# A change to a kernel

A Trainium2 kernel in Tile for eight cores. Each change is traced through the code before it is run; then its result is given, and at the end why.

## The inputs

From the reference program:

~~~python
kernel_name = 'mk_adaln_ffn_d1_seqx_r4_18b7fc'
~~~

The reference program's inputs, by name, type and shape, before any split over the cores:

~~~text
x: bfloat16 [64, 64, 1024]
cond_128: bfloat16 [64, 128]
L0_cond_W0: bfloat16 [128, 128]
L0_cond_b0: bfloat16 [128]
L0_cond_W1: bfloat16 [128, 128]
L0_cond_b1: bfloat16 [128]
L0_cond_W2: bfloat16 [128, 8]
L0_cond_b2: bfloat16 [8]
L0_cond_weight: bfloat16 [8, 64, 64, 1]
L0_cond_bias_k: bfloat16 [8, 64]
L0_ffn_w_gate: bfloat16 [2752, 1024]
L0_ffn_w_up: bfloat16 [2752, 1024]
L0_ffn_w_down: bfloat16 [1024, 2752]
~~~

## The kernel

This version passes the check below.

~~~python
import concourse.bass as bass
import concourse.tile as tile
from concourse import mybir
from concourse.libnrt import PhysicalAddress, get_dma_mask_from_physical, logical_to_physical_core_id
BF = mybir.dt.bfloat16
F32 = mybir.dt.float32
U16 = mybir.dt.uint16
OP = mybir.AluOpType
AF = mybir.ActivationFunctionType
AX = mybir.AxisListType
ET = mybir.EngineType
PS = bass.MemoryType.PSUM
GROUPS = [list(range(8))]
I_DIM = 2752
NEL = I_DIM * 1024
EPS = 1e-5
KB = 1024
def input_shard_spec():
    eight = ("core_a", "core_b", "hbm")
    return {
        "x": (eight, None),
        "cond_128": (eight, None),
        "L0_ffn_w_gate": (eight, None),
        "L0_ffn_w_up": (eight, None),
        "L0_ffn_w_down": (eight, None),
    }
def kernel(tc: tile.TileContext, ins: dict, outs: list) -> None:
    nc = tc.nc
    out = outs[0]
    x, cond = ins["x"], ins["cond_128"]
    w_gate, w_up, w_down = ins["L0_ffn_w_gate"], ins["L0_ffn_w_up"], ins["L0_ffn_w_down"]
    with (
        tc.tile_pool(name="keep", bufs=1) as keep,
        tc.tile_pool(name="big", bufs=1) as big,
        tc.tile_pool(name="psgu", bufs=2, space=PS) as psgu,
        tc.tile_pool(name="pstr", bufs=3, space=PS) as pstr,
        tc.tile_pool(name="pssm", bufs=1, space=PS) as pssm,
        tc.tile_pool(name="dram", bufs=1, space=bass.MemoryType.DRAM) as dram,
    ):
        hT = keep.tile([128, 8, 512], BF, name="hT")
        inter = keep.tile([128, 22, 512], BF, name="inter")
        x_sb = keep.tile([128, 4, 1024], BF, name="x_sb")
        stA = [keep.tile([128, 2, 8, 128], BF, name=f"stA{t}") for t in range(2)]
        stR = keep.tile([128, 2, 8, 88], BF, name="stR")
        stD = keep.tile([128, 22, 128], BF, name="stD")
        identb = keep.tile([128, 128], BF, name="identb")
        thr = keep.tile([128, 4], F32, name="thr")
        thrd = keep.tile([128, 2], F32, name="thrd")
        scal = keep.tile([128, 4], F32, name="scal")
        sumg_all = keep.tile([1, 8, 4], F32, name="sumg_all")
        sumd_all = keep.tile([1, 8, 2], F32, name="sumd_all")
        OFF_D = 64 * KB + 22528
        Ag = big.tile([128, 8, 1, 8, 128], BF, name="Ag", offset=0)
        Au = big.tile([128, 8, 1, 8, 128], BF, name="Au", offset=16 * KB)
        A1 = big.tile([128, 8, 2, 8, 128], BF, name="A1", offset=32 * KB)
        R1 = big.tile([128, 8, 2, 8, 88], BF, name="R1", offset=64 * KB)
        off = OFF_D
        def early(shape, dt, name):
            nonlocal off
            t = big.tile(shape, dt, name=name, offset=off)
            n = 1
            for s in shape[1:]:
                n *= s
            n *= 4 if dt == F32 else 2
            off += (n + 31) // 32 * 32
            return t
        natD = early([128, I_DIM], BF, "natD")
        natDr = early([128, 704], BF, "natDr")
        abd = early([128, I_DIM], BF, "abd")
        ta = early([128, 1024], BF, "ta")
        tb = early([128, 1024], BF, "tb")
        cst = early([128, 2], F32, "cst")
        crow = early([1, 128], F32, "crow")
        accd = early([128, 4], F32, "accd")
        sumd_mine = early([1, 2], F32, "sumd_mine")
        natG = early([128, 2, 1024], BF, "natG")
        natU = early([128, 2, 1024], BF, "natU")
        rstG = early([88, 1024], BF, "rstG")
        rstU = early([88, 1024], BF, "rstU")
        cT = early([128, 8], BF, "cT")
        condn = early([8, 128], BF, "condn")
        W0b = early([128, 128], BF, "W0b")
        W1b = early([128, 128], BF, "W1b")
        W2b = early([128, 8], BF, "W2b")
        bcol = early([128, 2], BF, "bcol")
        b2b = early([1, 8], BF, "b2b")
        wk = early([128, 4, 64], BF, "wk")
        bk = early([128, 4], BF, "bk")
        bkB = early([128, 4, 128], BF, "bkB")
        identf = early([128, 128], F32, "identf")
        id2 = early([128, 64], F32, "id2")
        oneb = early([128, 1], BF, "oneb")
        epsv = early([1, 4], F32, "epsv")
        ones1 = early([1, 8], F32, "ones1")
        row0 = early([128, 128], BF, "row0")
        awb = early([128, 2, 4, 64], BF, "awb")
        warm = early([128, 512], BF, "warm")
        acc = early([128, 2], F32, "acc")
        ab = [early([128, 1024], BF, f"ab{i}") for i in range(6)]
        sum_mine = early([1, 4], F32, "sum_mine")
        gel = early([1, 8], F32, "gel")
        OFF_W = 108 * KB
        Tt = big.tile([128, 4, 4, 256], BF, name="Tt", offset=OFF_W)
        Sb = [big.tile([128, 4, 4, 128], BF, name=f"Sb{i}", offset=OFF_W + 8 * KB + 4 * KB * i) for i in range(3)]
        Fb = [
            [big.tile([128, 256], F32, name=f"F{i}{v}", offset=OFF_W + 20 * KB + 4 * KB * i + KB * v) for v in range(4)]
            for i in range(2)
        ]
        def allgather(cc, k, dst, src, pat):
            inc = cc.remote_dma_broadcast_einops(dst[:], src[:], remote_sem=cc.sems[k], repeat=pat)
            cc.wait_inc(cc.sems[k], inc, acquire=[dst[:]])
        def quant(ap, n, th, nth):
            nc.vector.tensor_scalar(out=ta[:, 0:n], in0=ap, scalar1=nth, scalar2=-1.0, op0=OP.is_lt, op1=OP.mult)
            nc.vector.tensor_scalar(out=tb[:, 0:n], in0=ap, scalar1=th, scalar2=None, op0=OP.is_gt)
            nc.vector.tensor_tensor(out=ap, in0=ta[:, 0:n], in1=tb[:, 0:n], op=OP.add)
        def transposes(blocks, pt=None):
            if pt is None:
                pt = pstr.tile([128, 1024], BF, name="tr")
            o = 0
            for ap, kk, wd in blocks:
                nc.tensor.transpose(pt[0:wd, o : o + kk], ap, identb[0:kk, 0:kk])
                o += kk
            return pt
        def own_transposes(nat, t):
            return transposes([(nat[:, t, k * 128 : k * 128 + 128], 128, 128) for k in range(8)])
        def rest_transposes(j):
            rst = rstU if j else rstG
            return transposes(
                [(rst[:, k * 128 : k * 128 + 128], 88, 128) for k in range(8)],
                psgu.tile([128, 1024], BF, name="pu" if j else "pg"),
            )
        nab = 0
        def absb(src, p, n, dst=None):
            nonlocal nab
            if dst is None:
                dst = ab[nab]
                nab += 1
            nc.vector.tensor_scalar(
                out=dst[0:p, 0:n].bitcast(U16), in0=src.bitcast(U16), scalar1=0x7FFF, scalar2=None, op0=OP.bitwise_and
            )
            return dst
        def colsum(out_ap, src, p, n, first, last):
            cs = [(o, min(128, n - o)) for o in range(0, n, 128)]
            cs.insert(1, cs.pop())
            for i, (o, w) in enumerate(cs):
                nc.tensor.matmul(
                    out_ap[0:w],
                    lhsT=src[0:p, o : o + w],
                    rhs=oneb[0:p, :],
                    start=first and i == 0,
                    stop=last and i == len(cs) - 1,
                )
        eng_man = {ET.PE, ET.DVE, ET.Activation, ET.SP, ET.Pool}
        with (
            tc.manual_schedule(engines=eng_man),
            tc.collective(
                replica_groups=GROUPS, shared_outs=[sumg_all[:], Ag[:], Au[:], A1[:], R1[:], sumd_all[:]], sems=6
            ) as cc,
        ):
            def col(ap):
                return ap.rearrange("(p o) -> p o", o=1)
            nc.vector.memset(ones1[:], 1.0)
            nc.vector.memset(warm[:], 0.0)
            nc.scalar.dma_start(out=condn[:], in_=cond[:, :])
            nc.sync.dma_start(out=W0b[:], in_=ins["L0_cond_W0"][:, :])
            nc.scalar.activation(out=gel[:], in_=ones1[:], func=AF.Gelu)
            nc.scalar.dma_start(out=bcol[:, 0:1], in_=col(ins["L0_cond_b0"][:]))
            nc.sync.dma_start(out=natG[:], in_=w_gate[0:256, :].rearrange("(t p) h -> p t h", p=128))
            nc.scalar.dma_start(out=bcol[:, 1:2], in_=col(ins["L0_cond_b1"][:]))
            nc.sync.dma_start(out=W1b[:], in_=ins["L0_cond_W1"][:, :])
            nc.scalar.dma_start(out=rstG[:], in_=w_gate[256:344, :])
            nc.sync.dma_start(out=b2b[:], in_=ins["L0_cond_b2"][:].rearrange("(o k) -> o k", o=1))
            nc.sync.dma_start(out=natU[:], in_=w_up[0:256, :].rearrange("(t p) h -> p t h", p=128))
            nc.sync.dma_start(out=rstU[:], in_=w_up[256:344, :])
            xsrc = x[:, :, :].rearrange("b i h -> (b i) h").rearrange("(m p) h -> p m h", p=128)
            for q in range(2):
                nc.sync.dma_start(out=x_sb[:, :, q * 512 : q * 512 + 512], in_=xsrc[:, :, q * 512 : q * 512 + 512])
            nc.gpsimd.memset(identf[:], 0.0)
            nc.gpsimd.affine_select(
                out=identf[:], in_=identf[:], compare_op=OP.not_equal, fill=1.0, base=0, pattern=[[-1, 128]], channel_multiplier=1
            )
            nc.gpsimd.dma_start(out=W2b[:], in_=ins["L0_cond_W2"][:, :])
            wsrc = ins["L0_cond_weight"][:, :, :, :].rearrange("k o i u -> (k o) (i u)").rearrange("(c p) i -> p c i", p=128)
            nc.gpsimd.dma_start(out=wk[:], in_=wsrc)
            nc.gpsimd.dma_start(
                out=bk[:], in_=ins["L0_cond_bias_k"][:, :].rearrange("k o -> (k o)").rearrange("(c p) -> p c", p=128)
            )
            pid_dve = nc.vector.partition_id()
            nc.vector.memset(oneb[:], 1.0)
            nc.vector.memset(cst[:, 0:1], 1.0)
            nc.vector.memset(cst[:, 1:2], -1.0)
            nc.vector.memset(crow[:], 0.5 / NEL)
            nc.vector.memset(epsv[0:1, 0:2], EPS * NEL / 8)
            nc.vector.memset(epsv[0:1, 2:4], -EPS * NEL / 8)
            nc.vector.memset(row0[:], 0.0)
            nc.vector.memset(row0[0:1, :], 1.0)
            nc.vector.memset(awb[:], 0.0)
            nc.vector.tensor_copy(out=identb[:], in_=identf[:])
            pid_pe = nc.tensor.partition_id()
            pwm = psgu.tile([128, 512], F32, name="pg")
            def busy(n, w=512):
                for _ in range(n):
                    nc.tensor.matmul(pwm[:, 0:w], lhsT=warm[:, 0:128], rhs=warm[:, 0:w], start=True, stop=True)
            W1 = early([128, 128], F32, "W1")
            W2 = early([128, 8], F32, "W2")
            bc = early([128, 2], F32, "bc")
            b2 = early([1, 8], F32, "b2")
            nc.gpsimd.tensor_copy(out=bc[:, 0:1], in_=bcol[:, 0:1])
            nc.gpsimd.tensor_copy(out=W1[:], in_=W1b[:])
            nc.gpsimd.tensor_copy(out=bc[:, 1:2], in_=bcol[:, 1:2])
            nc.gpsimd.tensor_copy(out=W2[:], in_=W2b[:])
            nc.gpsimd.tensor_copy(out=b2[:], in_=b2b[:])
            busy(4)
            pc = pssm.tile([128, 8], BF, name="sm")
            nc.tensor.transpose(pc[:], condn[:], identb[0:8, 0:8])
            nc.vector.tensor_copy(out=cT[:], in_=pc[:])
            nc.vector.tensor_add(out=id2[:], in0=identf[:, 0:64], in1=identf[:, 64:128])
            busy(1, 256)
            p0 = pssm.tile([128, 8], F32, name="sm")
            nc.tensor.matmul(p0[:], lhsT=W0b[:], rhs=cT[:], start=True, stop=True)
            h1 = early([128, 8], F32, "h1")
            nc.scalar.activation(out=h1[:], in_=p0[:], func=AF.Gelu, bias=bc[:, 0:1])
            busy(3)
            aG0 = absb(natG[:, 0, :], 128, 1024)
            aG1 = absb(natG[:, 1, :], 128, 1024)
            ptg0 = own_transposes(natG, 0)
            p1 = pssm.tile([128, 8], F32, name="sm")
            nc.tensor.matmul(p1[:], lhsT=W1[:], rhs=h1[:], start=True, stop=True)
            h2 = early([128, 8], F32, "h2")
            nc.scalar.activation(out=h2[:], in_=p1[:], func=AF.Gelu, bias=bc[:, 1:2])
            aGr = absb(rstG[:], 88, 1024)
            busy(2, 384)
            p2 = pssm.tile([8, 8], F32, name="sm")
            nc.tensor.matmul(p2[:], lhsT=h2[:], rhs=W2[:], start=True, stop=False)
            nc.tensor.matmul(p2[:], lhsT=ones1[:], rhs=b2[:], start=False, stop=True)
            nmx = early([8, 1], F32, "nmx")
            nc.vector.tensor_reduce(out=nmx[:], in_=p2[:], axis=AX.X, op=OP.max, negate=True)
            ex = early([8, 8], F32, "ex")
            sm = early([8, 1], F32, "sme")
            nc.scalar.activation(out=ex[:], in_=p2[:], func=AF.Exp, bias=nmx[:], accum_out=sm[:])
            nc.scalar.copy(out=stA[0][:, 0, :, :], in_=ptg0[:].rearrange("p (a b) -> p a b", a=8))
            pq = psgu.tile([128, 2], F32, name="pu")
            colsum(pq[:, 0:1], aG0, 128, 1024, True, False)
            colsum(pq[:, 0:1], aG1, 128, 1024, False, False)
            colsum(pq[:, 0:1], aGr, 88, 1024, False, True)
            ptg1 = own_transposes(natG, 1)
            busy(2)
            aU0 = absb(natU[:, 0, :], 128, 1024)
            aU1 = absb(natU[:, 1, :], 128, 1024)
            rs = early([8, 1], F32, "rs")
            nc.vector.reciprocal(out=rs[:], in_=sm[:])
            att = early([8, 8], BF, "att")
            nc.vector.tensor_scalar(out=att[:], in0=ex[:], scalar1=rs[:], scalar2=None, op0=OP.mult)
            attb = early([128, 4, 8], F32, "attb")
            pa = pssm.tile([128, 4, 8], F32, name="sm")
            for c in range(4):
                for u in range(2):
                    nc.tensor.matmul(
                        pa[64 * u : 64 * u + 64, c, :],
                        lhsT=att[:, 2 * c + u : 2 * c + u + 1].broadcast_to([8, 64]),
                        rhs=identb[0:8, 0:8],
                        start=True,
                        stop=True,
                    )
            aUr = absb(rstU[:], 88, 1024)
            nc.vector.tensor_copy(out=attb[:], in_=pa[:])
            Rc = early([128, 4, 8, 64], BF, "Rc")
            def rc(eng, c, b0=0):
                eng.tensor_tensor(
                    out=Rc[:, c, b0:8, :],
                    in0=id2[:].unsqueeze(1).broadcast_to([128, 8 - b0, 64]),
                    in1=attb[:, c, b0:8].unsqueeze(2).broadcast_to([128, 8 - b0, 64]),
                    op=OP.mult,
                )
            def rc_act(bb):
                nc.scalar.activation(out=Rc[:, 3, bb, :], in_=id2[:], func=AF.Copy, scale=attb[:, 3, bb : bb + 1])
            colsum(pq[:, 1:2], aU0, 128, 1024, True, False)
            colsum(pq[:, 1:2], aU1, 128, 1024, False, False)
            colsum(pq[:, 1:2], aUr, 88, 1024, False, True)
            rc_act(0)
            rc_act(1)
            nc.scalar.copy(out=acc[:], in_=pq[:])
            rc_act(2)
            ptu0 = own_transposes(natU, 0)
            ps = pssm.tile([1, 4], F32, name="sm")
            for i in range(2):
                two = slice(2 * i, 2 * i + 2)
                nc.tensor.matmul(ps[0:1, two], lhsT=ones1[0:1, 0:1], rhs=epsv[:, two], start=True, stop=False)
                nc.tensor.matmul(ps[0:1, two], lhsT=cst[:, i : i + 1], rhs=acc[:], start=False, stop=True)
            nc.scalar.copy(out=sum_mine[:], in_=ps[:])
            rc_act(3)
            ptr = [rest_transposes(0)]
            nc.gpsimd.tensor_copy(out=bkB[:], in_=bk[:].unsqueeze(2).broadcast_to([128, 4, 128]))
            rc(nc.gpsimd, 2)
            rc(nc.vector, 0)
            allgather(cc, 0, sumg_all, sum_mine, "R p f -> S p R f")
            nc.gpsimd.dma_start(out=natD[:], in_=w_down[:, :])
            pid_pool = nc.gpsimd.partition_id()
            rc(nc.vector, 1)
            rc(nc.vector, 3, 4)
            nc.scalar.copy(out=stA[0][:, 1, :, :], in_=ptu0[:].rearrange("p (a b) -> p a b", a=8))
            pw = [psgu.tile([128, 4, 64], F32, name="pu"), pssm.tile([128, 4, 64], F32, name="sm")]
            pbB = psgu.tile([128, 512], F32, name="pg")
            order = (0, 2, 1, 3)
            for e in range(2):
                for i, c in enumerate(order):
                    nc.tensor.matmul(
                        pw[e][64 * e : 64 * e + 64, :, :],
                        lhsT=wk[:, c, :],
                        rhs=Rc[:, c, :, :].rearrange("p (m e) o -> p m e o", e=2)[:, :, e, :],
                        start=i == 0,
                        stop=i == 3,
                    )
            for i, c in enumerate(order):
                nc.tensor.matmul(
                    pbB[:], lhsT=bkB[:, c, :], rhs=Rc[:, c, :, :].rearrange("p a b -> p (a b)"), start=i == 0, stop=i == 3
                )
            agbB = early([128, 512], BF, "agbB")
            nc.scalar.copy(out=awb[0:64, 0, :, :], in_=pw[0][0:64, :, :])
            nc.vector.tensor_copy(out=awb[64:128, 1, :, :], in_=pw[1][64:128, :, :])
            nc.scalar.copy(out=stR[:, 0, :, :], in_=ptr[0][:, 0:704].rearrange("p (a b) -> p a b", a=8))
            nc.scalar.copy(out=agbB[:], in_=pbB[:])
            def own_quant(t, j, k0=0, k1=8):
                ap = stA[t][:, j, k0:k1, :].rearrange("p a b -> p (a b)")
                quant(ap, (k1 - k0) * 128, thr[:, j : j + 1], thr[:, 2 + j : 3 + j])
            phs = {}
            def hmat(k):
                phs[k] = psgu.tile([128, 512], F32, name="pg" if k % 2 else "pu")
                for m in range(4):
                    nc.tensor.matmul(
                        phs[k][:, m * 128 : m * 128 + 128],
                        lhsT=x_sb[:, m, k * 128 : k * 128 + 128],
                        rhs=awb[:, :, m, :],
                        start=m == 0,
                        stop=m == 3 and k in (1, 2),
                    )
            def hbias(k):
                if k in (1, 2):
                    nc.vector.tensor_tensor(out=hT[:, k, :], in0=phs[k][:], in1=agbB[:], op=OP.add)
                else:
                    nc.tensor.matmul(phs[k][:], lhsT=row0[:], rhs=agbB[:], start=False, stop=True)
                    nc.scalar.copy(out=hT[:, k, :], in_=phs[k][:])
            for k in range(4):
                hmat(k)
            for k in (0, 1, 3, 2):
                hbias(k)
            psb = pssm.tile([128, 32], F32, name="sm")
            nc.tensor.matmul(psb[:], lhsT=crow[:], rhs=sumg_all[:].rearrange("p r f -> p (r f)"), start=True, stop=True)
            nc.vector.tensor_reduce(out=thr[:], in_=psb[:].rearrange("p (r f) -> p f r", f=4), axis=AX.X, op=OP.add)
            for k in range(4, 8):
                hmat(k)
                hbias(k)
            ptu1 = own_transposes(natU, 1)
            ptr.append(rest_transposes(1))
            nc.scalar.copy(out=stA[1][:, 0, :, :], in_=ptg1[:].rearrange("p (a b) -> p a b", a=8))
            nc.scalar.copy(out=stR[:, 1, :, :], in_=ptr[1][:, 0:704].rearrange("p (a b) -> p a b", a=8))
            own_quant(0, 0, 0, 4)
            own_quant(0, 0, 4, 8)
            nc.scalar.copy(out=stA[1][:, 1, :, :], in_=ptu1[:].rearrange("p (a b) -> p a b", a=8))
            allgather(cc, 1, Ag, stA[0][:, 0:1, :, :], "R p a b c -> S p R a b c")
            own_quant(0, 1)
            allgather(cc, 2, Au, stA[0][:, 1:2, :, :], "R p a b c -> S p R a b c")
            nc.vector.memset(stD[64:128, 21, :], 0.0)
            for j in range(2):
                own_quant(1, j)
            allgather(cc, 3, A1, stA[1], "R p a b c -> S p R a b c")
            hTf = [hT[:, k, :] for k in range(8)]
            def gate(lg):
                pg = psgu.tile([128, 512], F32, name="pg")
                for k in range(8):
                    nc.tensor.matmul(pg[:], lhsT=lg(k), rhs=hTf[k], start=k == 0, stop=k == 7)
                gs = keep.tile([128, 512], BF, name="gs", bufs=2)
                nc.scalar.copy(out=gs[:], in_=pg[:])
                return gs
            def up(dst, lu, gs):
                pu = psgu.tile([128, 512], F32, name="pu")
                for k in range(8):
                    nc.tensor.matmul(pu[:], lhsT=lu(k), rhs=hTf[k], start=k == 0, stop=k == 7)
                nc.vector.tensor_tensor(out=dst, in0=pu[:], in1=gs[:], op=OP.mult)
            def pair(dst, lg, lu):
                up(dst, lu, gate(lg))
            def idst(j, t):
                sv = nc.vector.snap((pid_dve + j) % 8)
                return inter[:, bass.ds(sv * 2 + t, 1), :].rearrange("p a b -> p (a b)")
            T1, T2, T3, T4 = (Tt[:, i, :, :] for i in range(4))
            B11, B12 = (hT[:, 0:4, n * 256 : n * 256 + 256] for n in range(2))
            B21, B22 = (hT[:, 4:8, n * 256 : n * 256 + 256] for n in range(2))
            sub = lambda eng, o, x0, x1: eng.tensor_tensor(out=o, in0=x0, in1=x1, op=OP.subtract)
            sub(nc.vector, T1, B12, B11)
            sub(nc.vector, T2, B22, T1)
            sub(nc.vector, T3, B22, B12)
            sub(nc.vector, T4, B21, T2)
            pair(idst(0, 0), lambda k: stA[0][:, 0, k, :], lambda k: stA[0][:, 1, k, :])
            own1 = gate(lambda k: stA[1][:, 0, k, :])
            def rest_quant(j):
                quant(stR[:, j, :, :].rearrange("p a b -> p (a b)"), 704, thr[:, j : j + 1], thr[:, 2 + j : 3 + j])
                if j:
                    allgather(cc, 4, R1, stR, "R p a b c -> S p R a b c")
            def down_transposes(g):
                cs = range(g * 8, min(g * 8 + 8, 22))
                pt = pstr.tile([128, 8, 128], BF, name="tr")
                for c in cs:
                    if c < 16:
                        o = 344 * (c // 2) + 128 * (c % 2)
                        src = natD[:, o : o + 128]
                    else:
                        src = natDr[:, (c - 16) * 128 : min((c - 15) * 128, 704)]
                    wd = 128 if c < 21 else 64
                    nc.tensor.transpose(pt[0:wd, c - g * 8, :], src, identb[:])
                if g < 2:
                    nc.scalar.copy(out=stD[:, g * 8 : g * 8 + 8, :], in_=pt[:])
                else:
                    nc.scalar.copy(out=stD[:, 16:21, :], in_=pt[:, 0:5, :])
                    nc.scalar.copy(out=stD[0:64, 21, :], in_=pt[0:64, 5, :])
            def down_abs(i):
                cols = slice(i * 688, i * 688 + 688)
                nc.scalar.activation(out=abd[:, cols], in_=natD[:, cols], func=AF.Abs, accum_out=accd[:, i : i + 1])
            def down_exchange():
                psd = pssm.tile([1, 4], F32, name="sm")
                nc.tensor.matmul(psd[:], lhsT=cst[:, 0:1], rhs=accd[:], start=True, stop=True)
                nc.vector.tensor_reduce(out=sumd_mine[:, 1:2], in_=psd[:], axis=AX.X, op=OP.add)
                nc.vector.tensor_scalar(
                    out=sumd_mine[:, 0:1], in0=sumd_mine[:, 1:2], scalar1=EPS * NEL / 8, scalar2=None, op0=OP.add
                )
                nc.vector.tensor_scalar(
                    out=sumd_mine[:, 1:2], in0=sumd_mine[:, 0:1], scalar1=-1.0, scalar2=None, op0=OP.mult
                )
                allgather(cc, 5, sumd_all, sumd_mine, "R p f -> S p R f")
            def down_scale():
                psb2 = pssm.tile([128, 16], F32, name="sm")
                nc.tensor.matmul(
                    psb2[:], lhsT=crow[:], rhs=sumd_all[:].rearrange("p r f -> p (r f)"), start=True, stop=True
                )
                nc.vector.tensor_reduce(out=thrd[:], in_=psb2[:].rearrange("p (r f) -> p f r", f=2), axis=AX.X, op=OP.add)
            def down_quant(c0, c1):
                quant(stD[:, c0:c1, :].rearrange("p a b -> p (a b)"), (c1 - c0) * 128, thrd[:, 0:1], thrd[:, 1:2])
            def scales():
                ts = nc.vector.tensor_scalar
                ts(out=scal[:, 0:2], in0=thr[:, 0:2], scalar1=2.0, scalar2=-EPS, op0=OP.mult, op1=OP.add)
                ts(out=scal[:, 2:3], in0=thrd[:, 0:1], scalar1=2.0, scalar2=-EPS, op0=OP.mult, op1=OP.add)
                nc.vector.tensor_tensor(out=scal[:, 3:4], in0=scal[:, 0:1], in1=scal[:, 1:2], op=OP.mult)
                nc.vector.tensor_tensor(out=scal[:, 3:4], in0=scal[:, 3:4], in1=scal[:, 2:3], op=OP.mult)
            R2 = big.tile([128, 8, 1408], BF, name="R2", offset=0)
            def relayout(eng, k, j):
                cp = eng.copy if eng is nc.scalar else eng.tensor_copy
                if j == 0:
                    cp(out=R2[:, k, 0:704].rearrange("p (r i) -> p r i", r=8), in_=R1[:, :, 0, k, :])
                else:
                    cp(out=R2[:, k, 768:1384].rearrange("p (r i) -> p r i", r=7), in_=R1[:, 0:7, 1, k, :])
            def relayout_last():
                nc.scalar.copy(out=R2[:, :, 1384:1408], in_=R1[:, 7, 1, :, 0:24])
                nc.scalar.copy(out=R2[:, :, 704:768], in_=R1[:, 7, 1, :, 24:88])
            ids = {}
            def ident(eng, pid, j):
                if (eng, j) not in ids:
                    ids[eng, j] = eng.snap((pid + j) % 8)
                return ids[eng, j]
            class Task:
                def __init__(self, up_, blocks=None, r2=None, gt=None, dst=None):
                    self.up, self.blocks, self.r2, self.gt, self.dst = up_, blocks, r2, gt, dst
                def lw(self, i, k):
                    if self.r2 is not None:
                        return R2[:, k, self.r2 + 128 * i : self.r2 + 128 * i + 128]
                    buf, j, q = self.blocks[i]
                    sp = ident(nc.tensor, pid_pe, j)
                    return buf[:, bass.ds(sp, 1), q, k, :].rearrange("p a b -> p (a b)")
                def A(self, eng, pid, i, h):
                    if self.r2 is not None:
                        return R2[:, 4 * h : 4 * h + 4, self.r2 + 128 * i : self.r2 + 128 * i + 128]
                    buf, j, q = self.blocks[i]
                    sv = ident(eng, pid, j)
                    return buf[:, bass.ds(sv, 1), q, 4 * h : 4 * h + 4, :].rearrange("p a k b -> p (a k) b")
            tasks = []
            def add_pair(gb, ub, dst, at=None):
                gt = keep.tile([128, 2, 512], BF, name="gt", bufs=3) if False else None
                g = Task(False, *gb)
                u = Task(True, *ub, gt=g, dst=dst)
                return g, u
            def slot_dst(j, t):
                def f(eng, pid, c0, c1):
                    sv = ident(eng, pid, j)
                    return inter[:, bass.ds(sv * 2 + t, 1), c0:c1].rearrange("p a b -> p (a b)")
                return f
            def fix_dst(c):
                return lambda eng, pid, c0, c1: inter[:, c, c0:c1]
            prs = []
            for j in (1, 3, 5):
                prs.append(
                    add_pair(
                        ([(Ag, j, 0), (Ag, j + 1, 0)],), ([(Au, j, 0), (Au, j + 1, 0)],), (slot_dst(j, 0), slot_dst(j + 1, 0))
                    )
                )
            prs.append(add_pair(([(Ag, 7, 0), (A1, 7, 0)],), ([(Au, 7, 0), (A1, 7, 1)],), (slot_dst(7, 0), slot_dst(7, 1))))
            for j in (1, 3, 5):
                prs.append(
                    add_pair(
                        ([(A1, j, 0), (A1, j + 1, 0)],), ([(A1, j, 1), (A1, j + 1, 1)],), (slot_dst(j, 1), slot_dst(j + 1, 1))
                    )
                )
            for i in (0, 2):
                prs.append(add_pair((None, i * 128), (None, 768 + i * 128), (fix_dst(16 + i), fix_dst(17 + i))))
            g0, u0, g1, u1, g2, u2 = [t for p in prs[0:3] for t in p]
            tasks = [g0, g1, u0, g2, u1, u2] + [t for p in prs[3:] for t in p]
            def prep(n):
                if n >= len(tasks):
                    return
                t = tasks[n]
                S = t.S = Sb[n % 3]
                S1, S2, S3, S4 = (S[:, i, :, :] for i in range(4))
                v, g = (nc.vector, pid_dve), (nc.gpsimd, pid_pool)
                sub(nc.gpsimd, S3, t.A(*g, 0, 0), t.A(*g, 1, 0))
                nc.vector.tensor_tensor(out=S1, in0=t.A(*v, 1, 0), in1=t.A(*v, 1, 1), op=OP.add)
                sub(nc.vector, S2, S1, t.A(*v, 0, 0))
                sub(nc.vector, S4, t.A(*v, 0, 1), S2)
            rl = [(k, j) for k in range(8) for j in range(2)]
            sides = []
            def side():
                if sides:
                    relayout(nc.scalar, *sides.pop(0))
            def prod(ps, lw, rhs, start=False):
                for k in range(4):
                    nc.tensor.matmul(
                        ps[:], lhsT=lw(k), rhs=rhs[:, k, :], start=start and k == 0, stop=k == 3, skip_group_check=not start
                    )
            def finish(t):
                prod(t.b, lambda k: t.lw(1, 4 + k), T4)
                p1 = t.F[0]
                add = lambda o, x0, x1: nc.vector.tensor_tensor(out=o, in0=x0, in1=x1, op=OP.add)
                add(t.q[:, 1, 0:256], t.b[:], p1[:])
                if t.up:
                    nc.gpsimd.tensor_tensor(
                        out=t.dst[1](nc.gpsimd, pid_pool, 0, 512), in0=t.q[:, 1, :], in1=t.gt.q[:, 1, :], op=OP.mult
                    )
            def run(n):
                t = tasks[n]
                S = t.S
                sw = lambda i: lambda k: S[:, i, k, :]
                add = lambda o, x0, x1: nc.vector.tensor_tensor(out=o, in0=x0, in1=x1, op=OP.add)
                mul = lambda o, x0, x1: nc.vector.tensor_tensor(out=o, in0=x0, in1=x1, op=OP.mult)
                a = psgu.tile([128, 256], F32, name="pg")
                c = psgu.tile([128, 256], F32, name="pu")
                t.b = pstr.tile([128, 256], F32, name="tr")
                t.F = Fb[n % 2]
                t.q = keep.tile([128, 2, 512], BF, name="uq" if t.up else "gt", bufs=2 if t.up else 3)
                p1, p5, V, Q = t.F
                prod(a, lambda k: t.lw(0, k), B11, start=True)
                nc.scalar.copy(out=p1[:], in_=a[:])
                side()
                prod(t.b, sw(1), T2, start=True)
                add(V[:], t.b[:], p1[:])
                if n:
                    prep(n + 2)
                prod(c, sw(0), T1, start=True)
                nc.scalar.copy(out=p5[:], in_=c[:])
                side()
                nc.gpsimd.tensor_tensor(out=Q[:], in0=p1[:], in1=p5[:], op=OP.add)
                if n:
                    finish(tasks[n - 1])
                prod(a, lambda k: t.lw(0, 4 + k), B21)
                if t.up:
                    mul(t.dst[0](nc.vector, pid_dve, 0, 256), a[:], t.gt.q[:, 0, 0:256])
                else:
                    nc.scalar.copy(out=t.q[:, 0, 0:256], in_=a[:])
                prod(c, sw(3), B22)
                add(t.q[:, 0, 256:512], c[:], V[:])
                if t.up:
                    mul(t.dst[0](nc.vector, pid_dve, 256, 512), t.q[:, 0, 256:512], t.gt.q[:, 0, 256:512])
                side()
                side()
                prod(t.b, sw(2), T3)
                add(t.q[:, 1, 256:512], t.b[:], Q[:])
                if n == 0:
                    prep(2)
            nc.gpsimd.tensor_copy(
                out=natDr[:].rearrange("p (r i) -> p r i", r=8),
                in_=natD[:].rearrange("p (r i) -> p r i", r=8)[:, :, 256:344],
            )
            prep(0)
            up(idst(0, 1), lambda k: stA[1][:, 1, k, :], own1)
            prep(1)
            def step(n):
                run(n)
                if n in (1, 3):
                    rest_quant(n // 2)
                if n < 4:
                    down_abs(n)
                if 1 <= n < 4:
                    down_transposes(n - 1)
                if n == 4:
                    down_exchange()
                if n == 6:
                    down_scale()
                    scales()
                if 6 <= n < 12:
                    c = (0, 4, 8, 12, 16, 19, 22)
                    down_quant(c[n - 6], c[n - 5])
                if n == 7:
                    sides.extend(rl)
            for n in range(14):
                step(n)
            relayout_last()
        D = big.tile([128, 8, 22, 128], BF, name="D", offset=64 * KB)
        Sd = big.tile([128, 4, 11, 256], BF, name="Sd", offset=22 * KB)
        Td = [
            big.tile([128, 4, 11, 128], BF, name=f"Td{i}", offset=at * KB) for i, at in enumerate((44, 0, 116, 11))
        ]
        p1, p3, xv, xp = (big.tile([128, 512], F32, name=f"dn{i}", offset=(108 + 2 * i) * KB) for i in range(4))
        o = big.tile([128, 4, 1024], BF, name="o", offset=127 * KB + 512)
        dst = out[:, :, :].rearrange("b i h -> (b i) h").rearrange("(r m p) h -> m p r h", r=8, p=128)
        half = [(0, 256), (256, 256)]
        parts = [[(0, 512)], half]
        pieces = []
        for m in range(2):
            pieces.append((m, 0, 0, 512))
            for mm, n in ((m, 1), (m + 2, 1), (m + 2, 0)):
                pieces += [(mm, n, c0, w) for c0, w in parts[m]]
        allo = [dram.tile([128, 8, w], BF, name=f"allo{i}") for i, (_, _, _, w) in enumerate(pieces)]
        with (
            tc.manual_schedule(engines=eng_man),
            tc.collective(
                replica_groups=GROUPS, shared_outs=[D[:]] + [a[:] for a in allo], sems=1 + len(pieces)
            ) as cc,
        ):
            allgather(cc, 0, D, stD, "R p a b -> S p R a b")
            def down_S(c0, c1):
                S1, S2, S3, S4 = (Sd[:, i, c0:c1, :] for i in range(4))
                A11, A21 = (inter[:, c0:c1, i * 256 : i * 256 + 256] for i in range(2))
                A12, A22 = (inter[:, 11 + c0 : 11 + c1, i * 256 : i * 256 + 256] for i in range(2))
                nc.vector.tensor_tensor(out=S1, in0=A21, in1=A22, op=OP.add)
                sub(nc.vector, S2, S1, A11)
                sub(nc.vector, S3, A11, A21)
                sub(nc.vector, S4, A12, S2)
            nc.vector.memset(inter[64:128, 21, :], 0.0)
            for n in range(14, 18):
                run(n)
                if n in (15, 16):
                    down_S(2 * n - 30, 2 * n - 28)
                if n == 17:
                    down_S(4, 7)
            pg = psgu.tile([128, 512], F32, name="pg")
            for k in range(8):
                nc.tensor.matmul(pg[:], lhsT=R2[:, k, 512:640], rhs=hTf[k], start=k == 0, stop=k == 7)
            gs = keep.tile([128, 512], BF, name="gs", bufs=2)
            nc.scalar.copy(out=gs[:], in_=pg[:])
            finish(tasks[-1])
            B11, B12 = (D[:, 4 * n : 4 * n + 4, 0:11, :] for n in range(2))
            B21, B22 = (D[:, 4 * n : 4 * n + 4, 11:22, :] for n in range(2))
            T1, T2, T3, T4 = (t[:] for t in Td)
            for i in range(4):
                sub(nc.gpsimd, T3[:, i, :, :], B22[:, i, :, :], B12[:, i, :, :])
            up(inter[:, 20, :], lambda k: R2[:, k, 1280:1408], gs)
            pgu = psgu.tile([128, 512], F32, name="pg")
            for k in range(8):
                nc.tensor.matmul(pgu[:], lhsT=R2[:, k, 640:768], rhs=hTf[k], start=k == 0, stop=k == 7)
            gs = keep.tile([128, 512], BF, name="gs", bufs=2)
            nc.scalar.copy(out=gs[0:64, :], in_=pgu[64:128, :])
            down_S(7, 10)
            nc.vector.tensor_tensor(out=inter[0:64, 21, :], in0=pgu[0:64, :], in1=gs[0:64, :], op=OP.mult)
            down_S(10, 11)
            def dprod(ps, lw, rhs, c0, w, start=False):
                s0 = c0 // 128
                for c in range(11):
                    nc.tensor.matmul(
                        ps[:],
                        lhsT=lw(c),
                        rhs=rhs[:, s0 : s0 + w // 128, c, :],
                        start=start and c == 0,
                        stop=c == 10,
                        skip_group_check=not start,
                    )
            def scaled_add(x, y, out_):
                nc.vector.scalar_tensor_tensor(
                    out=out_, in0=x, scalar=scal[:, 3:4], in1=y, op0=OP.mult, op1=OP.add
                )
            sent = 0
            def send(ps, base):
                nonlocal sent
                m, n, c0, w = pieces[sent]
                cols = slice(n * 512 + c0, n * 512 + c0 + w)
                scaled_add(ps, base, o[:, m, cols])
                nc.scalar.dma_start(out=dst[m, :, 0, cols], in_=o[:, m, cols])
                send_to_rank0(tc, cc, cc.sems[1 + sent], allo[sent], o[:, m, cols], dst[m, :, 1:8, cols])
                sent += 1
            for m in range(2):
                rows = [slice(i * 256 + m * 128, i * 256 + m * 128 + 128) for i in range(2)]
                sl = slice(m * 128, m * 128 + 128)
                xs = lambda mm, n, c0, w: x_sb[:, mm, n * 512 + c0 : n * 512 + c0 + w]
                A = lambda i, h: lambda c: inter[:, 11 * h + c, rows[i]]
                S = lambda i: lambda c: Sd[:, i, c, sl]
                a = psgu.tile([128, 512], F32, name="pg")
                dprod(a, A(0, 0), B11, 0, 512, start=True)
                nc.scalar.copy(out=p1[:], in_=a[:])
                if m == 0:
                    for h in range(2):
                        two = slice(2 * h, 2 * h + 2)
                        sub(nc.vector, T1[:, two], B12[:, two], B11[:, two])
                cs, bs = [], []
                for c0, w in parts[m]:
                    f = slice(c0, c0 + w)
                    cs.append(psgu.tile([128, w], F32, name="pu"))
                    dprod(cs[-1], S(3), B22, c0, w, start=True)
                if m == 0:
                    sub(nc.vector, T2[:, 0:2], B22[:, 0:2], T1[:, 0:2])
                for (c0, w), c in zip(parts[m], cs):
                    f = slice(c0, c0 + w)
                    nc.vector.tensor_tensor(out=p3[:, f], in0=p1[:, f], in1=c[:], op=OP.subtract)
                if m == 0:
                    sub(nc.vector, T2[:, 2:4], B22[:, 2:4], T1[:, 2:4])
                scaled_add(p1[:], xs(m + 2, 0, 0, 512), xp[:])
                for c0, w in parts[m]:
                    f = slice(c0, c0 + w)
                    scaled_add(p3[:, f], xs(m + 2, 1, c0, w), p3[:, f])
                dprod(a, A(0, 1), B21, 0, 512)
                send(a[:], xs(m, 0, 0, 512))
                if m == 0:
                    for h in range(2):
                        two = slice(2 * h, 2 * h + 2)
                        sub(nc.vector, T4[:, two], B21[:, two], T2[:, two])
                for c0, w in parts[m]:
                    f = slice(c0, c0 + w)
                    bs.append(pstr.tile([128, w], F32, name="tr"))
                    dprod(bs[-1], S(1), T2, c0, w, start=True)
                    nc.vector.tensor_tensor(out=xv[:, f], in0=bs[-1][:], in1=p1[:, f], op=OP.add)
                    scaled_add(xv[:, f], xs(m, 1, c0, w), xv[:, f])
                for (c0, w), c in zip(parts[m], cs):
                    f = slice(c0, c0 + w)
                    dprod(c, S(0), T1, c0, w)
                    send(c[:], xv[:, f])
                    scaled_add(c[:], p3[:, f], p3[:, f])
                for (c0, w), b in zip(parts[m], bs):
                    dprod(b, S(2), T3, c0, w)
                    send(b[:], p3[:, c0 : c0 + w])
                for (c0, w), b in zip(parts[m], bs):
                    dprod(b, A(1, 1), T4, c0, w)
                    send(b[:], xp[:, c0 : c0 + w])
def send_to_rank0(tc, cc, sem, allo, src, dst):
    for arm in tc.SwitchCoreId([ET.Pool, ET.SP], n=256):
        node = arm.node_id_4 & 1
        base = arm.logical - arm.logical % 8
        phys = [logical_to_physical_core_id(base + r, node, trn_type="TRN2") for r in range(8)]
        r = arm.logical % 8
        masks = [get_dma_mask_from_physical(p, phys[0]) for p in phys]
        if r == 0:
            cc.wait_inc(sem, sum(bin(k).count("1") for k in masks[1:]), acquire=[allo[:]])
            tc.nc.sync.dma_start(out=dst, in_=allo[:, 1:8, :])
        else:
            pa = PhysicalAddress.from_phys(phys[0])
            cc.remote_dma(
                allo[:, r, :], src, remote_sem=sem, pid=pa.pnc, routing_id=pa.rid, dma_engine_mask=masks[r]
            )
~~~

## The check

Each version is built for the chip and then run in the instruction-level simulator with its race detector on. The run must end, and the outputs must be finite and agree with the reference within bounds. A version can fail by a data race, a semaphore race, a deadlock, NaN or inf, wrong values, a read of memory that it has not written, or a refusal by the build. The simulator fills memory that was never written with NaN and refuses most reads of bytes that still belong to an earlier tile. Tile gives a tile its slot at its first write; tiles of one tag take their slots in the order in which the code first writes them, while other ready work may be reordered; a deadlock over slots is found when the kernel is built. The race detector takes semaphore waits and drains, with what follows from them, as order. Queue order serves between TensorE's matmuls and transposes, except in the row-tile case below; on another engine it does not order a compute instruction's write after an earlier compute instruction's read, whatever the distance. It also counts as data races, when nothing orders them, two engines on one PSUM bank and 32-partition quadrant, reads included; two matmuls from different row tiles of one tiling mode into one bank and quadrant; and two Pool instructions in which different Q7 cores both read or both write the same 16 partitions, the cores being counted from each operand's start partition. A wait on an engine's compute instruction covers its earlier compute instructions. Most reads of SBUF or PSUM bytes last written under another tensor's name are refused, padding included.

## Change 1, to the kernel above

~~~diff
--- before.py
+++ after.py
@@ -37,11 +37,8 @@
         tc.tile_pool(name="pssm", bufs=1, space=PS) as pssm,
         tc.tile_pool(name="dram", bufs=1, space=bass.MemoryType.DRAM) as dram,
     ):
-        hT = keep.tile([128, 8, 512], BF, name="hT")
         inter = keep.tile([128, 22, 512], BF, name="inter")
         x_sb = keep.tile([128, 4, 1024], BF, name="x_sb")
-        stA = [keep.tile([128, 2, 8, 128], BF, name=f"stA{t}") for t in range(2)]
-        stR = keep.tile([128, 2, 8, 88], BF, name="stR")
         stD = keep.tile([128, 22, 128], BF, name="stD")
         identb = keep.tile([128, 128], BF, name="identb")
         thr = keep.tile([128, 4], F32, name="thr")
@@ -50,6 +47,12 @@
         sumg_all = keep.tile([1, 8, 4], F32, name="sumg_all")
         sumd_all = keep.tile([1, 8, 2], F32, name="sumd_all")
         OFF_D = 64 * KB + 22528
+        OFF_K = 138 * KB + 512
+        hT = big.tile([128, 8, 512], BF, name="hT", offset=OFF_K)
+        stA = [big.tile([128, 2, 8, 128], BF, name=f"stA{t}", offset=OFF_K + (8 + 4 * t) * KB) for t in range(2)]
+        gts = [big.tile([128, 2, 512], BF, name=f"gt{i}", offset=OFF_K + (16 + 2 * i) * KB) for i in range(3)]
+        uqs = [big.tile([128, 2, 512], BF, name=f"uq{i}", offset=OFF_K + (22 + 2 * i) * KB) for i in range(2)]
+        stR = big.tile([128, 2, 8, 88], BF, name="stR", offset=OFF_K + 26 * KB)
         Ag = big.tile([128, 8, 1, 8, 128], BF, name="Ag", offset=0)
         Au = big.tile([128, 8, 1, 8, 128], BF, name="Au", offset=16 * KB)
         A1 = big.tile([128, 8, 2, 8, 128], BF, name="A1", offset=32 * KB)
@@ -531,6 +534,7 @@
                     nc.gpsimd.tensor_tensor(
                         out=t.dst[1](nc.gpsimd, pid_pool, 0, 512), in0=t.q[:, 1, :], in1=t.gt.q[:, 1, :], op=OP.mult
                     )
+            nq = [0, 0]
             def run(n):
                 t = tasks[n]
                 S = t.S
@@ -541,7 +545,8 @@
                 c = psgu.tile([128, 256], F32, name="pu")
                 t.b = pstr.tile([128, 256], F32, name="tr")
                 t.F = Fb[n % 2]
-                t.q = keep.tile([128, 2, 512], BF, name="uq" if t.up else "gt", bufs=2 if t.up else 3)
+                t.q = (uqs[nq[1] % 2] if t.up else gts[nq[0] % 3])
+                nq[t.up] += 1
                 p1, p5, V, Q = t.F
                 prod(a, lambda k: t.lw(0, k), B11, start=True)
                 nc.scalar.copy(out=p1[:], in_=a[:])
@@ -614,12 +619,16 @@
             pieces.append((m, 0, 0, 512))
             for mm, n in ((m, 1), (m + 2, 1), (m + 2, 0)):
                 pieces += [(mm, n, c0, w) for c0, w in parts[m]]
-        allo = [dram.tile([128, 8, w], BF, name=f"allo{i}") for i, (_, _, _, w) in enumerate(pieces)]
+        at = [OFF_K] + [OFF_K + (8 + 4 * i) * KB for i in range(4)] + [56 * KB, 60 * KB]
+        allo = [
+            dram.tile([128, 8, w], BF, name=f"allo{i}")
+            if i < 4
+            else big.tile([128, 8, w], BF, name=f"allo{i}", offset=at[i - 4])
+            for i, (_, _, _, w) in enumerate(pieces)
+        ]
         with (
             tc.manual_schedule(engines=eng_man),
-            tc.collective(
-                replica_groups=GROUPS, shared_outs=[D[:]] + [a[:] for a in allo], sems=1 + len(pieces)
-            ) as cc,
+            tc.collective(replica_groups=GROUPS, shared_outs=[D[:]], sems=1) as cc,
         ):
             allgather(cc, 0, D, stD, "R p a b -> S p R a b")
             def down_S(c0, c1):
@@ -657,6 +666,10 @@
             down_S(7, 10)
             nc.vector.tensor_tensor(out=inter[0:64, 21, :], in0=pgu[0:64, :], in1=gs[0:64, :], op=OP.mult)
             down_S(10, 11)
+        with (
+            tc.manual_schedule(engines=eng_man),
+            tc.collective(replica_groups=GROUPS, shared_outs=[a[:] for a in allo], sems=len(pieces)) as cc,
+        ):
             def dprod(ps, lw, rhs, c0, w, start=False):
                 s0 = c0 // 128
                 for c in range(11):
@@ -679,7 +692,7 @@
                 cols = slice(n * 512 + c0, n * 512 + c0 + w)
                 scaled_add(ps, base, o[:, m, cols])
                 nc.scalar.dma_start(out=dst[m, :, 0, cols], in_=o[:, m, cols])
-                send_to_rank0(tc, cc, cc.sems[1 + sent], allo[sent], o[:, m, cols], dst[m, :, 1:8, cols])
+                send_to_rank0(tc, cc, cc.sems[sent], allo[sent], o[:, m, cols], dst[m, :, 1:8, cols])
                 sent += 1
             for m in range(2):
                 rows = [slice(i * 256 + m * 128, i * 256 + m * 128 + 128) for i in range(2)]
@@ -741,6 +754,7 @@
         r = arm.logical % 8
         masks = [get_dma_mask_from_physical(p, phys[0]) for p in phys]
         if r == 0:
+            cc.wait_entry_barrier(synchronizes=[allo[:]])
             cc.wait_inc(sem, sum(bin(k).count("1") for k in masks[1:]), acquire=[allo[:]])
             tc.nc.sync.dma_start(out=dst, in_=allo[:, 1:8, :])
         else:
~~~

### Trace

1. Hunks in order.
 - Keep pool: `hT`, `stA`, `stR` leave `keep`.
 - New block: `OFF_K = 138 * KB + 512`; `hT`, `stA0/1`, `gt0..2`, `uq0..1`, `stR` become `big` tiles at fixed offsets.
 - `nq = [0, 0]`, and `t.q` is chosen from `gts` or `uqs` in place of the rotating tags "gt" (3) and "uq" (2).
 - `allo`: pieces 0 to 3 stay in DRAM; pieces 4 and up become SBUF tiles at `at[i - 4]`.
 - The second collective keeps only `D` and one semaphore; a third opens after `down_S(10, 11)` with all `allo` and `len(pieces)` semaphores.
 - `send` indexes `cc.sems[sent]`.
 - Rank 0 gains `cc.wait_entry_barrier(synchronizes=[allo[:]])`.

2. Do the early tiles run into OFF_K? OFF_D = 65536+22528 = 88064. Up to `sumd_mine`: 5504+1408+5504+2048+2048+32+512+32+32 = 17120. `natG` to `rstU` add 12288 (29408). `cT` to `bk` add 1440 (30848). `bkB` 1024, `identf` 512, `id2` 256, three small tiles 96, `row0` 256, `awb` 1024, `warm` 1024, `acc` 32 reach 35072. Six `ab` reach 47360, `sum_mine` and `gel` 47424. The late ones: `W1` 512, then `W2`, `bc`, `b2`, `h1`, `h2`, `nmx`, `ex`, `sme`, `rs`, `att` at 32 each, `attb` 128, `Rc` 4096, `agbB` 1024, reaching 53504. The end is 141568; OFF_K is 141824. There are 256 bytes between them.

3. Other neighbours of OFF_K: `Fb` ends at 108+28 = 136 KiB, `o` at 127.5+8 = 135.5 KiB. Neither reaches 138.5 KiB. Inside the block: hT 0–8 KiB, stA0 8–12, stA1 12–16, gts 16–22, uqs 22–26, stR from 26 for 2816 bytes. These do not overlap one another.

4. Total space. `big` ends at 141824+26624+2816 = 171264. `keep`: inter 22528, x_sb 8192, stD 5632, identb 256, thr/thrd/scal 96, sumg_all 128, sumd_all 64, gs 2×1024, in all 38944. The sum is 210208 against 208 KiB = 212992, the usable figure that the Trainium skill's SBUF page gives as approximate. Before, it was 141568+38944+29440−4 rounded differently; that needs an exact count. hT 8192, stA 8192, stR 2816, gt 6144, uq 4096 make 29440, so the old total is 209952. The growth is 256 bytes, and about 2,600 remain.

5. Do fixed `gts`/`uqs` lose an ordering that the rotating tags gave? Tasks run g0,g1,u0,g2,u1,u2, then g,u in turn. Gates fall on n = 0,1,3,6,8,10,12,14,16, taking gt 0,1,2,0,1,2,0,1,2. gt0 from n=0 is read by u0 (n=2) and by `finish(u0)` in run(3); it is rewritten at n=6. gt1 from n=1 is read by u1 (n=4), whose finish is in run(5), and rewritten at n=8. In the middle, gt0 from n=6 is read at n=7 and finished in run(8), then rewritten at n=12. gt1 is last written at n=14 and gt2 at n=16, whose reader is n=17 and `finish(tasks[-1])`. Ups fall on n = 2,4,5,7,9,…: uq 0,1,0,1,0. u0's uq0 is read by Pool in run(3), rewritten in run(5). u2's uq0 finishes in run(6), rewritten at n=9. Each reuse is a write to the same tile after a traced reader, so the write-after-read is tracked and given a semaphore. `nq[t.up]` indexes with a bool, legal, and every half of `t.q` is written before it is read: 0:256, 256:512, row 1 upper half, then row 1 lower half in `finish`.

6. Pieces and `at`. m=0 gives four pieces of 512. m=1 gives one of 512 and six of 256: eleven. Index 4 is w=512, 8×512×2 = 8 KiB at OFF_K, exactly hT. Indices 5 to 8 take 4 KiB at +8, +12, +16, +20: stA0, stA1, gt0+gt1, gt2+uq0. Indices 9 and 10 are 56–60 and 60–64 KiB. `at` has seven entries for i−4 = 0..6. Does 56–64 meet a live tile? Td0 is 44–55 KiB, Sd 22–44, D starts at 64. Only A1 (32–64) lies under them, and its last read is `finish(tasks[13])` inside run(14).

7. Can a peer write allo into rank 0 while rank 0 still reads hT, stA, gts or A1? The third collective opens after the last users: hT in `up(inter[:, 20...` and the `pgu` matmuls, gts and uqs in `finish(tasks[-1])`, all in the second block. The shared tiles are declared as `shared_outs` at entry, so taking their slots must follow the release of the old tiles. With allo in the second collective, hT would still have been needed there; the split removes that conflict. Declaring the tiles early is harmless, since a slot is taken at the first write; `dn0` over `Tt` is declared in the same way while run(14) to run(17) still read `Tt`.

8. stA is also the source of remote broadcasts 1 to 3. Could those reads still be open when allo5 lands? The passing code already puts a tile over a remote source: `sum_mine` at 88064+47360 = 135424 lies inside `F10`, at 135168 to 136192. The release counts every accessor, the remote DMA's source read included, so reuse waits on it.

9. The entry barrier. Peers call `cc.remote_dma`, which must follow the collective's ready signals. Rank 0 sends nothing in the new collective, where formerly `allgather(cc, 0, D...)` sat in the same one. The added `cc.wait_entry_barrier(synchronizes=[allo[:]])` gives rank 0 that wait, in its arm, before `cc.wait_inc`. It runs eleven times, once for each piece with a different tile. How the builder treats the repeats is not printed, nor whether a wait in one arm counts for another; the printed lines show no conflict.

10. Semaphores. Second collective: sems=1, index 0 used by `allgather(cc, 0, D`. Third: eleven, indices 0 to 10 from `sent`, each with one count of mask bits per peer. All peers do one `remote_dma` per piece, so rank 0's awaited sum is reached, and no semaphore is shared by two pieces.

11. Operands. Rank 0 reads `allo[:, 1:8, :]`, [128,7,w], partitions on dim 0, into `dst[m, :, 1:8, cols]` of the same shape by SP; an SBUF source is legal for a DMA. Slots 1 to 7 are written by ranks 1 to 7 under the allo name; slot 0 is never written and never read. SBUF destinations of remote writes already occur in the broadcasts, and no crossbar transpose is in flight.

12. Names across the split: `B11`, `T1..T4`, `pieces`, `half`, `parts` and `scal` are function-level. `psgu` and `pstr` tiles of the second block (`pgu`, `pg`) are last read before the third opens, so slots are free for `a` and `cs`. At m=1, `cs` takes two "pu" and `bs` two "tr", as many as the bufs allow.

13. Forecast. No fault stands. The riskiest new access is a peer's write of allo4 over rank 0's hT; it is closed by opening the third `tc.collective` after the last hT matmul. The remaining doubt is the repeated barrier inside core arms. A pass is expected.

Verdict before the run: it passes the check (chance of passing: 77 in 100).

### Result

The version passed the check.

## Why change 1 passed

A near version deadlocked:

~~~text
concourse.bass_interp.DeadlockException: Deadlock detected!
Tile hT_120 (needed by I-440, InstTensorTensor from kernel.py::341) is waiting for a slot of tag 'offset=139264 bytes=8192 bufs=1 align_bytes=32' of pool 'big' (bufs=1); live tiles on the bytes of that tag's free slots: agbB_413.
Tile pu_447 (needed by I-448, InstMatmult from kernel.py::332) is waiting for a slot of tag 'pu' (without tag= or offset=, a tile's tag is its name) of pool 'psgu' (bufs=2); all of that tag's slots are held by pu_418, pu_428.
If the tiles on a line above must be live at the same time, raise bufs= for their tag or give some of them another tag.
[cut]
~~~

From that version to this one:

~~~diff
--- before.py
+++ after.py
@@ -48,9 +48,10 @@
         sumd_all = keep.tile([1, 8, 2], F32, name="sumd_all")
         OFF_D = 64 * KB + 22528
-        hT = big.tile([128, 8, 512], BF, name="hT", offset=136 * KB)
-        stA = [big.tile([128, 2, 8, 128], BF, name=f"stA{t}", offset=(144 + 4 * t) * KB) for t in range(2)]
-        gts = [big.tile([128, 2, 512], BF, name=f"gt{i}", offset=(152 + 2 * i) * KB) for i in range(3)]
-        uqs = [big.tile([128, 2, 512], BF, name=f"uq{i}", offset=(158 + 2 * i) * KB) for i in range(2)]
-        stR = big.tile([128, 2, 8, 88], BF, name="stR", offset=162 * KB)
+        OFF_K = 138 * KB + 512
+        hT = big.tile([128, 8, 512], BF, name="hT", offset=OFF_K)
+        stA = [big.tile([128, 2, 8, 128], BF, name=f"stA{t}", offset=OFF_K + (8 + 4 * t) * KB) for t in range(2)]
+        gts = [big.tile([128, 2, 512], BF, name=f"gt{i}", offset=OFF_K + (16 + 2 * i) * KB) for i in range(3)]
+        uqs = [big.tile([128, 2, 512], BF, name=f"uq{i}", offset=OFF_K + (22 + 2 * i) * KB) for i in range(2)]
+        stR = big.tile([128, 2, 8, 88], BF, name="stR", offset=OFF_K + 26 * KB)
         Ag = big.tile([128, 8, 1, 8, 128], BF, name="Ag", offset=0)
         Au = big.tile([128, 8, 1, 8, 128], BF, name="Au", offset=16 * KB)
@@ -619,5 +620,5 @@
             for mm, n in ((m, 1), (m + 2, 1), (m + 2, 0)):
                 pieces += [(mm, n, c0, w) for c0, w in parts[m]]
-        at = [(136 + 8 * i) * KB for i in range(1)] + [(144 + 4 * i) * KB for i in range(4)] + [56 * KB, 60 * KB]
+        at = [OFF_K] + [OFF_K + (8 + 4 * i) * KB for i in range(4)] + [56 * KB, 60 * KB]
         allo = [
             dram.tile([128, 8, w], BF, name=f"allo{i}")
~~~

The easiest place to break is `hT` against the last `early` tile, `agbB`. Tiles in `big` with fixed offsets share bytes, and Tile gives a tile its slot only when the live tiles on those bytes are released; the message shows that rule. `agbB` is read by every `hbias`, which writes `hT` in the same step: `in0=phs[k][:], in1=agbB[:]` or the `row0` matmul and then the copy. `hT` therefore needs its slot while `agbB` must stay live for the remaining `hbias` calls.

The `early` tiles run from 88064 to 141568, with `agbB` in the last 1024 bytes (140544 to 141568). `OFF_K = 138 * KB + 512` is 141824, which clears it by 256 bytes.

The near version put `hT` at `136 * KB`, 139264, ending at 147456, so it covered `agbB`. Its message says this: `hT_120`, needed by I-440, waits for the tag at 139264, with `agbB_413` live on the bytes. The `InstTensorTensor` is likely the vector add in `hbias`. The second line, `pu_447` behind `pu_418` and `pu_428`, likely follows: `phs` tiles that cannot be emptied into `hT` keep their slots. That cycle was found while building, so nothing reached a chip.

In the kernel before the change `hT` was in `keep`, apart from every `big` offset.

The trace in hindsight. Step 2 decided it: the `early` sum ends at 141568 and `OFF_K` at 141824, recounted and exact. Step 13 instead ranks the peer's write of `allo4` over `hT` as riskiest; the near version's run broke where step 2 looked.

False words: step 12, "as many as the bufs allow", holds for "pu" (two of 2) but not for "tr" (two of 3). Step 4, "29440−4 rounded differently": no 4 is subtracted; the plain sum is its own later 209952. Step 5's list of written halves holds for a gate only: an up task neither writes nor reads row 0, 0:256, of its `t.q`, so no unwritten read follows.

Step 9's repeated `wait_entry_barrier` and step 8's claim that the release counts the remote source read rested on builder behaviour not printed; the pass settles that neither fails here in the simulator.

To carry over. When tiles are moved to hand-set offsets beside a running allocator, add up that allocator to its last late tile, and check that no tile covers another that the instructions writing it still read.
